# A change to a kernel

A Trainium2 kernel in raw Bass. Each change is traced through the code before it is run; then its result is given, and at the end why.

## The inputs

From the reference program:

~~~python
kernel_name = 'mk_flamingo_gated_d1_seqx_r8_f64d92'
~~~

The reference program's inputs, by name, type and shape:

~~~text
x: float32 [32, 128, 128]
itok_S_0_31: int32 [128]
ctx_1024: float32 [32, 128, 128]
g_xattn: float32 [1]
g_ffn: float32 [1]
L0_ffn_router_W: float32 [128, 15]
L0_ffn_router_b: float32 [15]
L0_ffn_sW1: float32 [128, 128]
L0_ffn_sb1: float32 [128]
L0_ffn_sW2: float32 [128, 128]
L0_ffn_sb2: float32 [128]
L0_ffn_eW1: float32 [15, 128, 128]
L0_ffn_eb1: float32 [15, 128]
L0_ffn_eW2: float32 [15, 128, 128]
L0_ffn_eb2: float32 [15, 128]
~~~

## The kernel

This version passes the check below. Parts that the changes do not touch are left out, as marked.

~~~python
import numpy as np
import concourse.bass as bass
from concourse import mybir
from contextlib import ExitStack
F32 = mybir.dt.float32
F32R = mybir.dt.float32r
I32 = mybir.dt.int32
ALU = mybir.AluOpType
ACT = mybir.ActivationFunctionType
AX = mybir.AxisListType
EPS = 1e-5
TOPK = 3
def count(chunk, per, plus=0):
    k, r = chunk
    return k * (2 * per) + (r * per + plus)
def count_slot(chunk, per):
    k, r = chunk
    return k * per + ((r // 2 + 1) * per)
def held(eng, name, value):
    if isinstance(value, int):
        return value
    reg = eng.alloc_register(name)
    eng.reg_mov(reg, value)
    return reg
def before(chunk, n=1):
    return (chunk[0], chunk[1] - n)
def after(chunk):
    return (chunk[0], chunk[1] + 1)
def gated_moe_block(nc, x, itok, ctx_w, g_xattn, g_ffn, router_W, router_b, sW1, sb1, sW2, sb2,
                    eW1, eb1, eW2, eb2, out):
    NB, S, D = x.shape
    NMAT = ctx_w.shape[0]
    E = router_W.shape[1]
    NE = E + 1
    Q = 4
    TI = 4
    CS = Q * TI
    C = CS * NB
    NCHUNK = S // CS
    P = 128
    H = sW1.shape[1]
    assert D == P and H == P and NB == 32 and NCHUNK % 2 == 0
    NZ = 4
    NT = 8
    LAG = 5
    A_USUAL = dict(N1=0, T1=3, XT=3, CR=5, AX=6, S2=7, RS=9, NM=10, N2=10)
    B_USUAL = dict(T2=0, H2=0, LO=1, RT=2, SH=3, EX=3, CH=4, T3=7, CG=7)
    TY, YC, AY = 6, LAG - 1, 7
    def plan(c, last=NCHUNK):
        one, two = after(c), after(after(c))
        return [(one, B_USUAL)] * (last > 1) + [(two, A_USUAL)] * (last > 2)
    CTX_LOADS = 4
    CTX_BEFORE = 4
    CG = 4
    GROUP = [range(0, 3), range(3, 7), range(7, 11), range(11, 15)]
    PADK = TOPK + 5
    EW = E + 5
    DVE_LO = [1, 6, 10, 15]
    POOL_LO = [u for u in range(NE) if u not in DVE_LO]
    def lo_count(chunk, u, mine):
        return count(chunk, len(mine), len([v for v in mine if v <= u]))
    ctx = ExitStack()
    with ctx:
        def sb(name, shape, dt=F32):
            return ctx.enter_context(nc.sbuf_tensor(name, shape, dt))
        def ps(name, shape):
            return ctx.enter_context(nc.psum_tensor(name, shape, F32))
        def sem(name):
            return ctx.enter_context(nc.semaphore(name))
        scratch = nc.dram_tensor("gates_scratch", (NCHUNK, E, C), F32, kind="Internal").ap()
        ident = sb("ident", [P, P])
        ctxT = sb("ctxT", [P, NMAT, P])
        W1h, W1l = sb("W1h", [P, NE, H], F32R), sb("W1l", [P, NE, H], F32R)
        W2h, W2l = sb("W2h", [P, NE, D], F32R), sb("W2l", [P, NE, D], F32R)
        W2n = sb("W2n", [P, NE, D])
        rWh, rWl = sb("rWh", [P, NE], F32R), sb("rWl", [P, NE], F32R)
        rW = sb("rW", [P, NE])
        rb = sb("rb", [P, E])
        idx_raw, idx_neg, idx = sb("idx_raw", [1, S], I32), sb("idx_neg", [1, S], I32), sb("idx", [1, S], I32)
        gates_in, tg = sb("gates_in", [P, 2]), sb("tg", [P, 2])
        b1rows, b2rows, offrows = sb("b1rows", [NE, H]), sb("b2rows", [NE, D]), sb("offrows", [NE, D])
        b1T, nb1T, offT = sb("b1T", [P, NE]), sb("nb1T", [P, NE]), sb("offT", [P, NE])
        NTILE = NCHUNK * TI
        xs = sb("xs", [P, NTILE, D])
        xn = sb("xn", [P, TI, D])
        xn2 = sb("xn2", [P, TI, D])
        xnT = sb("xnT", [P, TI, P])
        Wg = [sb(f"Wg{p}", [P, CS, P]) for p in range(2)]
        x2h = [sb(f"x2h{p}", [P, C], F32R) for p in range(2)]
        x2l = [sb(f"x2l{p}", [P, C], F32R) for p in range(2)]
        stats1, mv1 = sb("stats1", [P, NTILE, 6]), sb("mv1", [P, NTILE, 2])
        veps1, rstd1, nmr1 = sb("veps1", [P, NTILE]), sb("rstd1", [P, NTILE]), sb("nmr1", [P, NTILE])
        stats2, mv2 = sb("stats2", [P, TI, 6]), sb("mv2", [P, TI, 2])
        veps2, rstd2, nmr2 = sb("veps2", [P, TI]), sb("rstd2", [P, TI]), sb("nmr2", [P, TI])
        mhalf = sb("mhalf", [P, NTILE])
        lg = sb("lg", [P, TI, E])
        ex = sb("ex", [P, TI, E])
        mx, sm, rs = sb("mx", [P, TI]), sb("sm", [P, TI]), sb("rs", [P, TI])
# ... lines 99 to 117 left out
        att = ps("att", [P, C])
        misc = ps("misc", [P, C])
        s_idx, s_gate, s_bias, s_w1, s_w2, s_rw = (sem(n) for n in
            ("idx_loaded", "g_loaded", "bias_loaded", "W1_loaded", "W2_loaded", "router_loaded"))
        s_ctx = [sem(f"ctx_loaded{n}") for n in range(CTX_LOADS)]
        s_x = [sem("x_first_loaded"), sem("x_second_loaded"), sem("x_rest_loaded")]
        s_wg = [sem(f"gathered{p}") for p in range(2)]
        s_scr = sem("gates_written")
        s_cwb = [sem(f"gates_spread{g}") for g in range(CG)]
        s_out = [sem(f"out_stored{p}") for p in range(2)]
        s_ident, s_idv, s_idxok, s_rwpad, s_tg = (sem(n) for n in
            ("ident_made", "idx_step", "idx_ready", "router_padded", "tanh_ready"))
        s_ctp, s_ctA, s_ctD = sem("ctx_transposed"), sem("ctx_copied_scalar"), sem("ctx_copied_vector")
        s_b1T, s_b1c, s_off, s_offc, s_offT, s_offr = (sem(n) for n in
            ("b1_transposed", "b1_copied", "off_summed", "off_copied", "off_transposed", "off_ready"))
        s_whi, s_wlo, s_w2lo, s_wrest = (sem(n) for n in ("W_hi_made", "W1_lo_made", "W2_lo_made", "rW_split"))
        s_zero = sem("zeros_set")
        s_fill, s_mh = sem("fillers_set"), sem("minus_half_set")
# ... lines 136 to 139 left out
        s_t1, s_e1, s_att, s_x1, s_t2, s_x2h, s_x2l = (sem(n) for n in
            ("xn_transposed", "xnT_copied", "att_done", "x1_ready", "xn2_transposed", "x2_hi", "x2_lo"))
        s_lg, s_lb, s_mx, s_sub, s_exp, s_sm, s_rc, s_pr, s_top, s_low, s_mr, s_cw = (sem(n) for n in
            ("logits", "logits_biased", "logit_max", "logits_shifted", "exps", "exp_sum", "exp_sum_inv",
             "probs", "top8", "top3", "top_removed", "gates"))
        s_t3, s_cwT = sem("gates_transposed"), sem("gatesT_copied")
        s_z, s_a, s_hi, s_loP, s_loD, s_h2 = (sem(n) for n in
            ("z_done", "t_ready", "t_hi", "t_lo_pool", "t_lo_vector", "y_added"))
        s_y, s_ys, s_t4, s_fin = (sem(n) for n in ("y_done", "y_copied", "y_transposed", "out_ready"))
        block = ctx.enter_context(nc.Block())
        LOOPS = (NCHUNK - 4) // 2
        TAIL = [(LOOPS, 1), (LOOPS, 2), (LOOPS, 3)]
        def load_x(eng, c0, c1, loaded):
            for q in range(Q):
                rows = x.rearrange("b (c q i) d -> q b c (i d)", q=Q, i=TI)[q, :, c0:c1, :]
                eng.dma_start(xs[32 * q:32 * q + 32, c0 * TI:c1 * TI, :].rearrange("p (c i) d -> p c (i d)", i=TI),
                              rows).then_inc(loaded, 16)
        @block.sync
        def _(sp):
            def matrices_of(c):
                k, r = c
                return nc.values_load_multi_w_load_instructions(
                    idx[0:1, bass.ds(k * (2 * CS) + r * CS, CS)], engines=(sp.engine,), min_val=0, max_val=NMAT - 1,
                    skip_runtime_bounds_check_because="brought into range on the chip")[1]
            def gather(c, at, own=range(CS)):
                k, r = c
                if r >= 3 and own[0] == 0:
                    sp.wait_ge(s_att, count(before(c, 2), 1, 1))
                if r == 1:
                    sp.wait_ge(s_ctA, NMAT // TI // 2)
                    sp.wait_ge(s_ctD, NMAT // TI // 2)
                for n in own:
                    sp.dma_start(Wg[r % 2][:, n, :],
                                 ctxT[:, bass.ds(at[n], 1), :].rearrange("p a o -> p (a o)"))\
                      .then_inc(s_wg[r % 2], 16)
            def write_gates(c):
                k, r = c
                sp.wait_ge(s_cwT, count(c, 1, 1))
                sp.dma_start(scratch[bass.ds(k * 2 + r, 1), :, :].rearrange("a e c -> (a e) c"),
                             cwT[r % 2][0:E, :]).then_inc(s_scr, 16)
            def spread_gates(c, groups=range(CG)):
                k, r = c
                if groups[0] == 0:
                    written = held(sp, f"written{r}", count(c, 16, 16))
                used = [held(sp, f"used{r}_{g}", count(before(c), NE, GROUP[g][-1] + 2)) if r >= 1 else 0
                        for g in groups]
                if r == 0:
                    sp.wait_ge(s_wlo, 2)
                    sp.wait_ge(s_ctp, NMAT // TI)
                if groups[0] == 0:
                    sp.wait_ge(s_scr, written)
                for g, u in zip(groups, used):
                    es = GROUP[g]
                    if r >= 1:
                        sp.wait_ge(s_a, u)
                    src = scratch[bass.ds(k * 2 + r, 1), es[0]:es[-1] + 1, :].rearrange("a e c -> (a e c)")
                    sp.dma_start(cwB[:, es[0]:es[-1] + 1, :].rearrange("p e c -> p (e c)"),
                                 src.partition_broadcast(P)).then_inc(s_cwb[g], 16)
            def store(c):
                k, r = c
                sp.wait_ge(s_fin, count(c, 1, 1))
                for q in range(Q):
                    rows = out[:, bass.ds(k * (2 * CS) + (r * CS + TI * q), TI), :]
                    sp.dma_start(rows.rearrange("b i d -> b (i d)"),
                                 ob[r % 2][32 * q:32 * q + 32, :, :].rearrange("p i d -> p (i d)"))\
                      .then_inc(s_out[r % 2], 16)
            per = NMAT // CTX_LOADS
            for n in range(CTX_LOADS):
                sp.dma_start(ctxn[:, n * per:(n + 1) * per, :],
                             ctx_w[n * per:(n + 1) * per].rearrange("m o d -> o m d")).then_inc(s_ctx[n], 16)
            sp.dma_start(W1n[:, 0, :], sW1).then_inc(s_w1, 16)
            sp.dma_start(W1n[:, 1:NE, :], eW1.rearrange("e d h -> d e h")).then_inc(s_w1, 16)
            load_x(sp, 1, 2, s_x[1])
            load_x(sp, 2, NCHUNK, s_x[2])
            sp.dma_start(W2n[:, 0, :], sW2).then_inc(s_w2, 16)
            sp.dma_start(W2n[:, 1:NE, :], eW2.rearrange("e h d -> h e d")).then_inc(s_w2, 16)
            sp.wait_ge(s_idxok, 1)
            gather((0, 1), matrices_of((0, 1)))
            at = matrices_of((0, 2))
# ... lines 219 to 234 left out
            beside((0, 0))
            with sp.Fori(0, LOOPS) as k:
                for r in (1, 2):
                    beside((k, r))
# ... lines 239 to 242 left out
            for p in range(2):
                sp.wait_ge(s_out[p], 16 * Q * (NCHUNK // 2))
        @block.gpsimd
        def _(pool):
            pool.memset(ident[:, :], 0.0).then_inc(s_ident, 1)
            pool.wait_ge(s_ident, 1)
            pool.affine_select(out=ident[:, :], in_=ident[:, :], compare_op=ALU.not_equal, fill=1.0,
                               base=0, pattern=[[-1, P]], channel_multiplier=1).then_inc(s_ident, 1)
            pool.memset(cw[:, :, E:NE], 1.0).then_inc(s_fill, 1)
            pool.memset(pr[:, :, E:EW], -1.0).then_inc(s_fill, 1)
            pool.memset(mhalf[:, :], -0.5).then_inc(s_mh, 1)
            pool.memset(xnT0[:, :, :, :], 0.0).then_inc(s_zero, 1)
            pool.wait_ge(s_mh, 1)
            def rsqrt(veps, rstd, ve, rsd, turn):
                pool.wait_ge(ve, turn)
                pool.tensor_tensor(rstd, veps, mhalf[:, 0:veps.shape[-1]], ALU.pow).then_inc(rsd, 1)
            rsqrt(veps1[:, 0:TI], rstd1[:, 0:TI], s_ve, s_rs1, 1)
            rsqrt(veps1[:, TI:2 * TI], rstd1[:, TI:2 * TI], s_ve, s_rs1, 2)
            rsqrt(veps2[:, :], rstd2[:, :], s_ve2, s_rs2, 1)
            half = NE // 2
            for m in range(2):
                pool.wait_ge(s_whi, m + 3)
                sl = slice(m * half, (m + 1) * half)
                pool.tensor_tensor(W2l[:, sl, :], W2n[:, sl, :], W2h[:, sl, :].bitcast(F32),
                                   ALU.subtract).then_inc(s_w2lo, 1)
            rsqrt(veps2[:, :], rstd2[:, :], s_ve2, s_rs2, 2)
            rsqrt(veps1[:, 2 * TI:NTILE], rstd1[:, 2 * TI:NTILE], s_ve, s_rs1, 3)
            def experts(c, todo):
                for u in range(NE):
                    for f, at in todo:
                        if at.get("RS") == u:
                            rsqrt(veps2[:, :], rstd2[:, :], s_ve2, s_rs2, count(f, 1, 1))
                    if u not in POOL_LO:
                        continue
                    n = u % NT
                    pool.wait_ge(s_hi, count(c, NE, u + 1))
                    if c[1] > 0 or u >= NT:
                        pool.wait_ge(s_h2, count(c, NE, u + 1 - NT))
                    pool.tensor_tensor(tl[n][:, :], t[n], th[n][:, :].bitcast(F32),
                                       ALU.subtract).then_inc(s_loP, 1)
            experts((0, 0), plan((0, 0)))
            with pool.Fori(0, LOOPS) as k:
                for r in (1, 2):
                    experts((k, r), plan((k, r)))
            for n, c in enumerate(TAIL):
                experts(c, plan(c, len(TAIL) - n))
        @block.tensor
        def _(pe):
            def product(ps_out, wh, wl, xh, xl, start, stop, inc=None):
                nc.tensor.matmul(ps_out, wh, xh, start=start, stop=False)
                nc.tensor.matmul(ps_out, wh, xl, start=False, stop=False)
                return nc.tensor.matmul(ps_out, wl, xh, start=False, stop=stop)
            def transpose_xn(c):
                if c[1] > 1:
                    pe.wait_ge(s_x2h, count(c, 1))
                    pe.wait_ge(s_x2l, count(c, 1))
                elif c[1] == 1:
                    pe.wait_ge(s_e1, 1)
                pe.wait_ge(s_xn, count(c, 2, 2))
                for i in range(TI):
                    mm = nc.tensor.transpose(tp[:, i * P:(i + 1) * P], xn[:, i, :], ident[:, :])
                mm.then_inc(s_t1, 1)
            def cross(c):
                pe.wait_ge(s_e1, count(c, 1, 1))
                if c[1] % 2:
                    pe.wait_ge(s_wg[1], count_slot(c, 16 * CS))
                else:
                    pe.wait_ge(s_wg[0], count_slot(before(c, 2), 16 * CS))
                pe.wait_ge(s_x1, count(c, 1))
                if c[1] > 1:
                    pe.wait_ge(s_cwT, count(before(c), 1))
                for i in range(TI):
                    for q in range(Q):
                        mm = nc.tensor.matmul(att[32 * q:32 * q + 32, i * D:(i + 1) * D],
                                              xnT[:, i, 32 * q:32 * q + 32], Wg[c[1] % 2][:, TI * q + i, :],
                                              start=True, stop=True)
                mm.then_inc(s_att, 1)
            def cross_first():
                pe.wait_ge(s_e1, 1)
                pe.wait_ge(s_ctA, NMAT // TI // 2)
                pe.wait_ge(s_ctD, NMAT // TI // 2)
                for i in range(TI):
                    for q in range(Q):
                        mm = nc.tensor.matmul(att[:, i * D:(i + 1) * D], xnT0[:, i, q, :],
                                              ctxT[:, bass.ds(at[TI * q + i], 1), :].rearrange("p a o -> p (a o)"),
                                              start=q == 0, stop=q == Q - 1)
                mm.then_inc(s_att, 1)
            def transpose_xn2(c):
                if c[1] == 0:
                    pe.wait_ge(s_e1, 2)
                pe.wait_ge(s_xn2, count(c, 2, 2))
                for i in range(TI):
                    mm = nc.tensor.transpose(tp[:, i * P:(i + 1) * P], xn2[:, i, :], ident[:, :])
                mm.then_inc(s_t2, 1)
            def router(c):
                p = c[1] % 2
                pe.wait_ge(s_x2h, count(c, 1, 1))
                pe.wait_ge(s_x2l, count(c, 1, 1))
                if c[1] == 0:
                    pe.wait_ge(s_wrest, 2)
                if c[1] > 2:
                    pe.wait_ge(s_fin, count(before(c, 2), 1))
                for i in range(TI):
                    sl = slice(i * P, (i + 1) * P)
                    mm = product(misc[:, i * NE:(i + 1) * NE], x2h[p][:, sl], x2l[p][:, sl],
                                 rWh[:, :], rWl[:, :], True, True)
                mm.then_inc(s_lg, 1)
            def transpose_gates(c, more=True):
                pe.wait_ge(s_cw, count(c, 1, 1))
                if more:
                    pe.wait_ge(s_x1, count(c, 1, 2))
                for i in range(TI):
                    mm = nc.tensor.transpose(att[0:NE, i * P:(i + 1) * P], cw[:, i, :], ident[:, :])
                mm.then_inc(s_t3, 1)
            def first(c, u):
                p = c[1] % 2
                if u == 0:
                    pe.wait_ge(s_x2l, count(c, 1, 1))
                if c[1] > 0 or u >= NZ:
                    pe.wait_ge(s_a, count(c, NE, u + 1 - NZ))
                product(z[u % NZ][:, :], W1h[:, u, :], W1l[:, u, :], x2h[p][:, :], x2l[p][:, :],
                        True, True).then_inc(s_z, 1)
            def second(c, u):
                n = u % NT
                if u == 0 and c[1] > 0:
                    pe.wait_ge(s_ys, count(c, 1))
                pe.wait_ge(s_hi, count(c, NE, u + 1))
                if u in POOL_LO:
                    pe.wait_ge(s_loP, lo_count(c, u, POOL_LO))
                else:
                    pe.wait_ge(s_loD, lo_count(c, u, DVE_LO))
                product(y[:, :], W2h[:, u, :], W2l[:, u, :], th[n][:, :], tl[n][:, :],
                        u == 0, False).then_inc(s_h2, 1)
            def finish_y(c):
                nc.tensor.matmul(y[:, :], offrows[:, :], cwT[c[1] % 2][:, :], start=False, stop=True)\
                  .then_inc(s_y, 1)
            def transpose_y(c, logits_of):
                pe.wait_ge(s_ys, count(c, 1, 1))
                pe.wait_ge(s_lb, count(logits_of, 1, 1))
                for i in range(TI):
                    mm = nc.tensor.transpose(misc[:, i * P:(i + 1) * P], ysb[:, i * P:(i + 1) * P], ident[:, :])
                mm.then_inc(s_t4, 1)
            def transpose_ctx(m):
                pe.wait_ge(s_ctx[m * CTX_LOADS * TI // NMAT], 16)
                if m >= NZ:
                    pe.wait_ge(s_ctD if m % 2 else s_ctA, (m - NZ) // 2 + 1)
                for i in range(TI):
                    mm = nc.tensor.transpose(z[m % NZ][:, i * P:(i + 1) * P], ctxn[:, m * TI + i, :], ident[:, :])
                mm.then_inc(s_ctp, 1)
            pe.wait_ge(s_ident, 2)
            for m in range(CTX_BEFORE):
                transpose_ctx(m)
            transpose_xn((0, 0))
            for m in range(CTX_BEFORE, NMAT // TI):
                transpose_ctx(m)
            pe.wait_ge(s_bias, 64)
            nc.tensor.transpose(misc[:, 0:NE], b1rows[:, :], ident[0:NE, 0:NE]).then_inc(s_b1T, 1)
            pe.wait_ge(s_idxok, 1)
            at = nc.values_load_multi_w_load_instructions(
                idx[0:1, 0:CS], engines=(pe.engine,), min_val=0, max_val=NMAT - 1,
                skip_runtime_bounds_check_because="brought into range on the chip")[1]
            cross_first()
            transpose_xn((0, 1))
            transpose_xn2((0, 0))
            pe.wait_ge(s_b1c, 2)
            router((0, 0))
            cross((0, 1))
            pe.wait_ge(s_w2, 32)
            pe.wait_ge(s_lb, 1)
            for e in range(NE):
                mm = nc.tensor.matmul(misc[:, e:e + 1], W2n[:, (e + 1) % NE, :], b1T[:, e:e + 1], start=True, stop=True)
            mm.then_inc(s_off, 1)
            transpose_gates((0, 0))
            pe.wait_ge(s_wlo, 2)
            def experts(c, todo, left=NCHUNK):
                for u in range(NE):
                    first(c, u)
                    if u == 0 and c[1] == 0:
                        pe.wait_ge(s_offc, 1)
                        nc.tensor.transpose(misc[0:NE, P:2 * P], offT[:, :], ident[:, :]).then_inc(s_offT, 1)
                    if u == LAG - 1 and c[1] == 0:
                        pe.wait_ge(s_offr, 1)
                        pe.wait_ge(s_w2lo, 2)
                    if u >= LAG:
                        second(c, u - LAG)
                    elif c[1] > 0:
                        second(before(c), NE + u - LAG)
                    if u == LAG - 1 and c[1] > 0:
                        finish_y(before(c))
                    for f, at in todo:
                        if at.get("T1") == u:
                            transpose_xn(f)
                        if at.get("CR") == u:
                            cross(f)
                        if at.get("T2") == u:
                            transpose_xn2(f)
                        if at.get("RT") == u:
                            router(f)
                        if at.get("T3") == u:
                            transpose_gates(f, left > 2)
                    if u == TY and c[1] > 0:
                        transpose_y(before(c), after(c) if left > 1 else c)
            experts((0, 0), plan((0, 0)))
            with pe.Fori(0, LOOPS) as k:
                for r in (1, 2):
                    experts((k, r), plan((k, r)))
            for n, c in enumerate(TAIL):
                experts(c, plan(c, len(TAIL) - n), len(TAIL) - n)
            for u in range(NE - LAG, NE):
                second(c, u)
            finish_y(c)
            transpose_y(c, c)
        @block.scalar
        def _(act):
            load_x(act, 0, 1, s_x[0])
            act.dma_start(idx_raw[:, :], itok.rearrange("(a n) -> a n", a=1)).then_inc(s_idx, 16)
            act.dma_start(gates_in[:, 0:1], g_xattn.partition_broadcast(P)).then_inc(s_gate, 16)
            act.dma_start(gates_in[:, 1:2], g_ffn.partition_broadcast(P)).then_inc(s_gate, 16)
            act.dma_start(b1rows[0:E, :], eb1).then_inc(s_bias, 16)
            act.dma_start(b1rows[E:NE, :], sb1.rearrange("(a n) -> a n", a=1)).then_inc(s_bias, 16)
            act.dma_start(b2rows[0:E, :], eb2).then_inc(s_bias, 16)
            act.dma_start(b2rows[E:NE, :], sb2.rearrange("(a n) -> a n", a=1)).then_inc(s_bias, 16)
            act.dma_start(rW[:, 0:E], router_W).then_inc(s_rw, 16)
            act.dma_start(rb[:, :], router_b.partition_broadcast(P)).then_inc(s_rw, 16)
            def norm(c, i0, dst, rstd, nmr, done, dyn):
                k, r = c
                for i in (i0, i0 + 1):
                    at = bass.ds(k * (2 * TI) + (r * TI + i), 1)
                    own = at if dyn else slice(i, i + 1)
                    last = nc.scalar.activation(dst[:, i, :], xs[:, at, :].rearrange("p a d -> p (a d)"),
                                                ACT.Identity, bias=nmr[:, own], scale=rstd[:, own])
                last.then_inc(done, 1)
            def norm1(c, i0):
                norm(c, i0, xn, rstd1, nmr1, s_xn, True)
            def norm2(c, i0):
                norm(c, i0, xn2, rstd2, nmr2, s_xn2, False)
            def copy_xnT(c):
                act.wait_ge(s_t1, count(c, 1, 1))
                if c[1] > 1:
                    act.wait_ge(s_att, count(c, 1))
                nc.scalar.activation(xnT[:, :, :].rearrange("p i t -> p (i t)"), tp[:, :], ACT.Copy).then_inc(s_e1, 1)
            def hi_x2(c):
                act.wait_ge(s_t2, count(c, 1, 1))
                if c[1] > 1:
                    act.wait_ge(s_z, count(before(c), NE))
                nc.scalar.activation(x2h[c[1] % 2][:, :], tp[:, :], ACT.Copy).then_inc(s_x2h, 1)
            def exps(c):
                act.wait_ge(s_sub, count(c, 1, 1))
                nc.scalar.activation(ex[:, :, :].rearrange("p i e -> p (i e)"),
                                     lg[:, :, :].rearrange("p i e -> p (i e)"), ACT.Exp).then_inc(s_exp, 1)
            def copy_gates(c):
                act.wait_ge(s_t3, count(c, 1, 1))
                if c[1] > 1:
                    act.wait_ge(s_y, count(before(c), 1))
                    act.wait_ge(s_scr, count(before(c), 16))
                nc.scalar.activation(cwT[c[1] % 2][:, :], att[0:NE, :], ACT.Copy).then_inc(s_cwT, 1)
            def copy_y(c):
                act.wait_ge(s_y, count(c, 1, 1))
                if c[1] > 0:
                    act.wait_ge(s_t4, count(c, 1))
                nc.scalar.activation(ysb[:, :], y[:, :], ACT.Copy).then_inc(s_ys, 1)
            def experts(c, todo):
                for u in range(NE):
                    n = u % NT
                    for f, at in todo:
                        if at.get("N1") == u:
                            act.wait_ge(s_t1, count(f, 1))
                        if at.get("N2") == u:
                            act.wait_ge(s_nm2, count(f, 1, 1))
                            act.wait_ge(s_t2, count(f, 1))
                    act.wait_ge(s_a, count(c, NE, u + 1))
                    if c[1] > 0 or u >= NT:
                        act.wait_ge(s_h2, count(c, NE, u + 1 - NT))
                    nc.scalar.activation(th[n][:, :], t[n], ACT.Copy).then_inc(s_hi, 1)
                    for f, at in todo:
                        for half in range(2):
                            if at.get("N1") == u - half:
                                norm1(f, 2 * half)
                            if at.get("N2") == u - half:
                                norm2(f, 2 * half)
                        if at.get("XT") == u:
                            copy_xnT(f)
                        if at.get("H2") == u:
                            hi_x2(f)
                        if at.get("EX") == u:
                            exps(f)
                        if at.get("CG") == u:
                            copy_gates(f)
                    if u == YC and c[1] > 0:
                        copy_y(before(c))
            def copy_ctx(m):
                act.wait_ge(s_ctp, m + 1)
                nc.scalar.activation(ctxT[:, m * TI:(m + 1) * TI, :].rearrange("p m o -> p (m o)"), z[m % NZ][:, :],
                                     ACT.Copy).then_inc(s_ctA, 1)
            def hi_weights(raw, hi, loaded):
                half = NE // 2
                act.wait_ge(loaded, 32)
                for m in range(2):
                    sl = slice(m * half, (m + 1) * half)
                    nc.scalar.activation(hi[:, sl, :].rearrange("p e h -> p (e h)"),
                                         raw[:, sl, :].rearrange("p e h -> p (e h)"), ACT.Copy).then_inc(s_whi, 1)
            act.wait_ge(s_gate, 32)
            nc.scalar.activation(tg[:, :], gates_in[:, :], ACT.Tanh).then_inc(s_tg, 1)
            for m in range(0, CTX_BEFORE, 2):
                copy_ctx(m)
            act.wait_ge(s_nm1, 1)
            norm1((0, 0), 0)
            norm1((0, 0), 2)
            for m in range(CTX_BEFORE, NMAT // TI, 2):
                copy_ctx(m)
            act.wait_ge(s_t1, 1)
            act.wait_ge(s_zero, 1)
            for q in range(Q):
                own = slice(32 * q, 32 * q + 32)
                last = nc.scalar.activation(xnT0[:, :, q, own], tp[:, :].rearrange("p (i t) -> p i t", i=TI)[:, :, own],
                                            ACT.Copy)
            last.then_inc(s_e1, 1)
            hi_weights(W1n, W1h, s_w1)
            act.wait_ge(s_nm1, 2)
            act.wait_ge(s_t1, 1)
            norm1((0, 1), 0)
            norm1((0, 1), 2)
            copy_xnT((0, 1))
            act.wait_ge(s_nm2, 1)
            norm2((0, 0), 0)
            norm2((0, 0), 2)
            hi_x2((0, 0))
            hi_weights(W2n, W2h, s_w2)
            exps((0, 0))
            copy_gates((0, 0))
# ... lines 573 to 585 left out
        def _(dve):
            def means(stats, mv, veps, first, n, bn, ag, ve, turn, filled=False):
                if filled:
                    dve.wait_ge(s_fill, 2)
                dve.wait_ge(bn, turn)
                for i in range(first, first + n):
                    last = nc.vector.bn_aggr(mv[:, i, :], stats[:, i, :])
                last.then_inc(ag, 1)
                dve.wait_ge(ag, turn)
                nc.vector.tensor_scalar_add(veps[:, first:first + n], mv[:, first:first + n, 1], EPS).then_inc(ve, 1)
            def shifts(mv, rstd, nmr, first, n, rsd, nm, turn):
                dve.wait_ge(rsd, turn)
                nc.vector.scalar_tensor_tensor(nmr[:, first:first + n], mv[:, first:first + n, 0], -1.0,
                                               rstd[:, first:first + n], ALU.mult, ALU.mult).then_inc(nm, 1)
            def stats1_of(first, n, turn, last=True):
                dve.wait_ge(s_x[turn - 1], 16 * Q)
                for i in range(first, first + n):
                    bn = nc.vector.bn_stats(stats1[:, i, :], xs[:, i, :])
                if last:
                    bn.then_inc(s_bn, 1)
            def x_of(c, i=0, n=TI):
                k, r = c
                return xs[:, bass.ds(k * (2 * TI) + (r * TI + i), n), :].rearrange("p i d -> p (i d)")
            def add_cross(c):
                dve.wait_ge(s_att, count(c, 1, 1))
                if c[1] > 0:
                    dve.wait_ge(s_xn, count(c, 2, 2))
                nc.vector.scalar_tensor_tensor(x_of(c), att[:, :], tg[:, 0:1], x_of(c), ALU.mult, ALU.add)\
                  .then_inc(s_x1, 1)
            def stats2_of(c, i0):
                for i in (i0, i0 + 1):
                    last = nc.vector.bn_stats(stats2[:, i, :], x_of(c, i, 1))
                last.then_inc(s_bn2, 1)
            def lo_x2(c):
                p = c[1] % 2
                dve.wait_ge(s_x2h, count(c, 1, 1))
                nc.vector.tensor_tensor(x2l[p][:, :], tp[:, :], x2h[p][:, :].bitcast(F32),
                                        ALU.subtract).then_inc(s_x2l, 1)
            def over_experts(a):
                return a[:, :].unsqueeze(2).to_broadcast([P, TI, E])
            def shift_logits(c):
                dve.wait_ge(s_lg, count(c, 1, 1))
                if c[1] > 0:
                    dve.wait_ge(s_exp, count(c, 1))
                nc.vector.tensor_tensor(lg[:, :, :], misc[:, 0:TI * NE].rearrange("p (i e) -> p i e", i=TI)[:, :, 0:E],
                                        rb[:, :].unsqueeze(1).to_broadcast([P, TI, E]), ALU.add).then_inc(s_lb, 1)
                dve.wait_ge(s_lb, count(c, 1, 1))
                nc.vector.reduce_max(mx[:, :], lg[:, :, :], AX.X).then_inc(s_mx, 1)
                dve.wait_ge(s_mx, count(c, 1, 1))
                nc.vector.tensor_tensor(lg[:, :, :], lg[:, :, :], over_experts(mx), ALU.subtract).then_inc(s_sub, 1)
            def choose(c):
                dve.wait_ge(s_exp, count(c, 1, 1))
                nc.vector.reduce_sum(sm[:, :], ex[:, :, :], AX.X).then_inc(s_sm, 1)
                dve.wait_ge(s_sm, count(c, 1, 1))
                nc.vector.reciprocal(rs[:, :], sm[:, :]).then_inc(s_rc, 1)
                dve.wait_ge(s_rc, count(c, 1, 1))
# ... lines 642 to 655 left out
                if c[1] > 0:
                    dve.wait_ge(s_t3, count(c, 1))
                nc.vector.tensor_tensor(cw[:, :, 0:E], pr[:, :, 0:E], rest[:, :, 0:E], ALU.subtract).then_inc(s_cw, 1)
            def add_y(c):
                k, r = c
                p = r % 2
                dve.wait_ge(s_t4, count(c, 1, 1))
                if r >= 2:
                    dve.wait_ge(s_out[p], count_slot(before(c, 2), 16 * Q))
                nc.vector.scalar_tensor_tensor(ob[p][:, :, :].rearrange("p i d -> p (i d)"), misc[:, :], tg[:, 1:2],
                                               x_of(c), ALU.mult, ALU.add).then_inc(s_fin, 1)
            def scale(c, u):
                n = u % NT
                k, r = c
                dve.wait_ge(s_z, count(c, NE, u + 1))
                if r > 0 or u >= NT:
                    v = (u - NT) % NE
                    of = c if u >= NT else before(c)
                    dve.wait_ge(s_hi, count(c, NE, u + 1 - NT))
                    if v in POOL_LO:
                        dve.wait_ge(s_loP, lo_count(of, v, POOL_LO))
                    else:
                        dve.wait_ge(s_loD, lo_count(of, v, DVE_LO))
                if u == 0:
                    nc.vector.tensor_scalar(t[n], z[u % NZ][:, :], nb1T[:, 0:1], None, ALU.max).then_inc(s_a, 1)
                    return
                for g, es in enumerate(GROUP):
                    if es[0] == u - 1:
                        dve.wait_ge(s_cwb[g], count(c, 16, 16))
                nc.vector.scalar_tensor_tensor(t[n], z[u % NZ][:, :], nb1T[:, u:u + 1],
                                               cwB[:, u - 1, :], ALU.max, ALU.mult).then_inc(s_a, 1)
            def low(c, u):
                n = u % NT
                dve.wait_ge(s_hi, count(c, NE, u + 1))
                if c[1] > 0 or u >= NT:
                    dve.wait_ge(s_h2, count(c, NE, u + 1 - NT))
                nc.vector.tensor_tensor(tl[n][:, :], t[n], th[n][:, :].bitcast(F32),
                                        ALU.subtract).then_inc(s_loD, 1)
            def aggregate2(c, turn):
                dve.wait_ge(s_fill, 2)
                dve.wait_ge(s_bn2, turn)
                for i in range(TI):
                    last = nc.vector.bn_aggr(mv2[:, i, :], stats2[:, i, :])
                last.then_inc(s_ag2, 1)
                dve.wait_ge(s_ag2, count(c, 1, 1))
                nc.vector.tensor_scalar_add(veps2[:, :], mv2[:, :, 1], EPS).then_inc(s_ve2, 1)
            def experts(c, todo):
                turn = 0
                for u in range(NE):
                    for f, at in todo:
                        if at.get("S2") == u:
                            turn = held(dve, f"ln2_turn{f[1]}", count(f, 2, 2))
                            if at["AX"] < u:
                                dve.wait_ge(s_x1, count(f, 1, 1))
                    scale(c, u)
                    if u == 0 and c[1] == 0:
                        dve.wait_ge(s_offT, 1)
                        nc.vector.tensor_tensor(offrows[:, :], misc[0:NE, P:2 * P], b2rows[:, :], ALU.add)\
                          .then_inc(s_offr, 1)
                    if u - 1 in DVE_LO:
                        low(c, u - 1)
                    for f, at in todo:
                        if at.get("AX") == u:
                            add_cross(f)
                            if at["S2"] == u:
                                dve.wait_ge(s_x1, count(f, 1, 1))
                        if at.get("S2") == u:
                            stats2_of(f, 0)
                        if at.get("S2") == u - 1:
                            stats2_of(f, 2)
                            aggregate2(f, turn)
                        if at.get("NM") == u:
                            shifts(mv2, rstd2, nmr2, 0, TI, s_rs2, s_nm2, count(f, 1, 1))
                        if at.get("LO") == u:
                            lo_x2(f)
                        if at.get("SH") == u:
                            shift_logits(f)
                        if at.get("CH") == u:
                            choose(f)
                    if u == AY and c[1] > 0:
                        add_y(before(c))
                if NE - 1 in DVE_LO:
                    low(c, NE - 1)
            dve.wait_ge(s_idx, 16)
            nc.vector.tensor_scalar(idx_neg[:, :], idx_raw[:, :], 0.0, float(NMAT), ALU.is_lt, ALU.mult).then_inc(s_idv, 1)
            dve.wait_ge(s_idv, 1)
            nc.vector.tensor_tensor(idx_raw[:, :], idx_raw[:, :], idx_neg[:, :], ALU.add).then_inc(s_idv, 1)
            dve.wait_ge(s_idv, 2)
            nc.vector.tensor_scalar(idx[:, :], idx_raw[:, :], 0.0, float(NMAT - 1), ALU.max, ALU.min).then_inc(s_idxok, 1)
            def copy_ctx(m):
                dve.wait_ge(s_ctp, m + 1)
                nc.vector.tensor_copy(ctxT[:, m * TI:(m + 1) * TI, :].rearrange("p m o -> p (m o)"), z[m % NZ][:, :])\
                  .then_inc(s_ctD, 1)
            for m in range(1, CTX_BEFORE, 2):
                copy_ctx(m)
            stats1_of(0, TI, 1)
            means(stats1, mv1, veps1, 0, TI, s_bn, s_ag, s_ve, 1)
            shifts(mv1, rstd1, nmr1, 0, TI, s_rs1, s_nm1, 1)
            for m in range(CTX_BEFORE + 1, NMAT // TI, 2):
                copy_ctx(m)
            nc.vector.memset(rW[:, E:NE], 0.0).then_inc(s_rwpad, 1)
            dve.wait_ge(s_rwpad, 1)
            dve.wait_ge(s_rw, 32)
            nc.vector.tensor_copy(rWh[:, :], rW[:, :]).then_inc(s_wrest, 1)
            dve.wait_ge(s_wrest, 1)
            nc.vector.tensor_tensor(rWl[:, :], rW[:, :], rWh[:, :].bitcast(F32), ALU.subtract).then_inc(s_wrest, 1)
            dve.wait_ge(s_b1T, 1)
            nc.vector.tensor_copy(b1T[:, :], misc[:, 0:NE]).then_inc(s_b1c, 1)
            nc.vector.tensor_scalar(nb1T[:, 0:1], misc[:, E:NE], -1.0, None, ALU.mult)
            nc.vector.tensor_scalar(nb1T[:, 1:NE], misc[:, 0:E], -1.0, None, ALU.mult).then_inc(s_b1c, 1)
            stats1_of(TI, TI, 2)
            means(stats1, mv1, veps1, TI, TI, s_bn, s_ag, s_ve, 2)
            half = NE // 2
            for m in range(2):
                dve.wait_ge(s_whi, m + 1)
                sl = slice(m * half, (m + 1) * half)
                nc.vector.tensor_tensor(W1l[:, sl, :], W1n[:, sl, :], W1h[:, sl, :].bitcast(F32),
                                        ALU.subtract).then_inc(s_wlo, 1)
            shifts(mv1, rstd1, nmr1, TI, TI, s_rs1, s_nm1, 2)
            dve.wait_ge(s_tg, 1)
            dve.wait_ge(s_xn, 2)
            add_cross((0, 0))
# ... lines 778 to 782 left out
            split = 5 * TI
            stats1_of(2 * TI, split - 2 * TI, 3, False)
            lo_x2((0, 0))
            stats1_of(split, NTILE - split, 3)
            dve.wait_ge(s_fill, 2)
            shift_logits((0, 0))
            choose((0, 0))
            add_cross((0, 1))
            dve.wait_ge(s_x1, 2)
            stats2_of((0, 1), 0)
            stats2_of((0, 1), 2)
            aggregate2((0, 1), 4)
            means(stats1, mv1, veps1, 2 * TI, NTILE - 2 * TI, s_bn, s_ag, s_ve, 3)
            shifts(mv2, rstd2, nmr2, 0, TI, s_rs2, s_nm2, 2)
            dve.wait_ge(s_off, 1)
            nc.vector.tensor_copy(offT[:, :], misc[:, 0:NE]).then_inc(s_offc, 1)
            shifts(mv1, rstd1, nmr1, 2 * TI, NTILE - 2 * TI, s_rs1, s_nm1, 3)
            experts((0, 0), plan((0, 0)))
            with dve.Fori(0, LOOPS) as k:
                for r in (1, 2):
                    experts((k, r), plan((k, r)))
            for n, c in enumerate(TAIL):
                experts(c, plan(c, len(TAIL) - n))
            add_y(c)
_INS = ['x', 'itok_S_0_31', 'ctx_1024', 'g_xattn', 'g_ffn', 'L0_ffn_router_W', 'L0_ffn_router_b', 'L0_ffn_sW1',
        'L0_ffn_sb1', 'L0_ffn_sW2', 'L0_ffn_sb2', 'L0_ffn_eW1', 'L0_ffn_eb1', 'L0_ffn_eW2', 'L0_ffn_eb2']
def kernel(**inputs):
# ... lines 810 to 812 left out
    from concourse.bass_utils import run_bass_kernel_spmd as _run
    nc = _bacc.Bacc("TRN2", target_bir_lowering=False, num_devices=1)
    arrays, args = {}, []
    for name in _INS:
        a = _np.ascontiguousarray(inputs[name])
        arrays[f"in_{name}"] = a
        args.append(nc.dram_tensor(f"in_{name}", a.shape, _mybir.dt.from_np(a.dtype), kind="ExternalInput").ap())
    x = arrays["in_x"]
    out = nc.dram_tensor("out_dram", x.shape, _mybir.dt.from_np(x.dtype), kind="ExternalOutput").ap()
# ... lines 822 to 825 left out
~~~

## The check

Each version is built for the chip and then run in the instruction-level simulator with its race detector on. The run must end, and the outputs must be finite and agree with the reference within bounds. A version can fail by a data race, a semaphore race, a deadlock, NaN or inf, wrong values, a read of memory that it has not written, or a refusal by the build. The simulator fills memory that was never written with NaN and refuses most reads of bytes that still belong to an earlier tile. The race detector takes semaphore waits and drains, with what follows from them, as order. Queue order serves between TensorE's matmuls and transposes, except in the row-tile case below; on another engine it does not order a compute instruction's write after an earlier compute instruction's read, whatever the distance. It also counts as data races, when nothing orders them, two engines on one PSUM bank and 32-partition quadrant, reads included; two matmuls from different row tiles of one tiling mode into one bank and quadrant; and two Pool instructions in which different Q7 cores both read or both write the same 16 partitions, the cores being counted from each operand's start partition. A wait on an engine's compute instruction covers its earlier compute instructions. Most reads of SBUF or PSUM bytes last written under another tensor's name are refused, padding included.

## Change 1, to the kernel above

~~~diff
--- before.py
+++ after.py
@@ -50,9 +50,9 @@
         one, two = after(c), after(after(c))
         return [(one, B_USUAL)] * (last > 1) + [(two, A_USUAL)] * (last > 2)
     CTX_LOADS = 4
-    CTX_BEFORE = 4
+    CTX_PE, CTX_ACT, CTX_DVE = 6, 4, 2
     CG = 4
-    GROUP = [range(0, 3), range(3, 7), range(7, 11), range(11, 15)]
+    GROUP = [range(0, 2), range(2, 6), range(6, 10), range(10, 15)]
     PADK = TOPK + 5
     EW = E + 5
     DVE_LO = [1, 6, 10, 15]
@@ -73,7 +73,7 @@
         W1h, W1l = sb("W1h", [P, NE, H], F32R), sb("W1l", [P, NE, H], F32R)
         W2h, W2l = sb("W2h", [P, NE, D], F32R), sb("W2l", [P, NE, D], F32R)
         W2n = sb("W2n", [P, NE, D])
-        rWh, rWl = sb("rWh", [P, NE], F32R), sb("rWl", [P, NE], F32R)
+        rWs = sb("rWs", [P, 2, NE], F32R)
         rW = sb("rW", [P, NE])
         rb = sb("rb", [P, E])
         idx_raw, idx_neg, idx = sb("idx_raw", [1, S], I32), sb("idx_neg", [1, S], I32), sb("idx", [1, S], I32)
@@ -149,8 +149,8 @@
         block = ctx.enter_context(nc.Block())
         LOOPS = (NCHUNK - 4) // 2
         TAIL = [(LOOPS, 1), (LOOPS, 2), (LOOPS, 3)]
-        def load_x(eng, c0, c1, loaded):
-            for q in range(Q):
+        def load_x(eng, c0, c1, loaded, quarters=range(Q)):
+            for q in quarters:
                 rows = x.rearrange("b (c q i) d -> q b c (i d)", q=Q, i=TI)[q, :, c0:c1, :]
                 eng.dma_start(xs[32 * q:32 * q + 32, c0 * TI:c1 * TI, :].rearrange("p (c i) d -> p c (i d)", i=TI),
                               rows).then_inc(loaded, 16)
@@ -203,6 +203,7 @@
                     sp.dma_start(rows.rearrange("b i d -> b (i d)"),
                                  ob[r % 2][32 * q:32 * q + 32, :, :].rearrange("p i d -> p (i d)"))\
                       .then_inc(s_out[r % 2], 16)
+            load_x(sp, 0, 1, s_x[0], range(0, 2))
             per = NMAT // CTX_LOADS
             for n in range(CTX_LOADS):
                 sp.dma_start(ctxn[:, n * per:(n + 1) * per, :],
@@ -344,8 +345,10 @@
                     pe.wait_ge(s_fin, count(before(c, 2), 1))
                 for i in range(TI):
                     sl = slice(i * P, (i + 1) * P)
-                    mm = product(misc[:, i * NE:(i + 1) * NE], x2h[p][:, sl], x2l[p][:, sl],
-                                 rWh[:, :], rWl[:, :], True, True)
+                    nc.tensor.matmul(misc[:, i * 2 * NE:(i + 1) * 2 * NE], x2h[p][:, sl],
+                                     rWs[:, :, :].rearrange("p h e -> p (h e)"), start=True, stop=False)
+                    mm = nc.tensor.matmul(misc[:, i * 2 * NE:i * 2 * NE + NE], x2l[p][:, sl], rWs[:, 0, :],
+                                          start=False, stop=True)
                 mm.then_inc(s_lg, 1)
             def transpose_gates(c, more=True):
                 pe.wait_ge(s_cw, count(c, 1, 1))
@@ -378,7 +381,7 @@
                   .then_inc(s_y, 1)
             def transpose_y(c, logits_of):
                 pe.wait_ge(s_ys, count(c, 1, 1))
-                pe.wait_ge(s_lb, count(logits_of, 1, 1))
+                pe.wait_ge(s_lb, count(logits_of, 2, 2))
                 for i in range(TI):
                     mm = nc.tensor.transpose(misc[:, i * P:(i + 1) * P], ysb[:, i * P:(i + 1) * P], ident[:, :])
                 mm.then_inc(s_t4, 1)
@@ -390,10 +393,10 @@
                     mm = nc.tensor.transpose(z[m % NZ][:, i * P:(i + 1) * P], ctxn[:, m * TI + i, :], ident[:, :])
                 mm.then_inc(s_ctp, 1)
             pe.wait_ge(s_ident, 2)
-            for m in range(CTX_BEFORE):
+            for m in range(CTX_PE):
                 transpose_ctx(m)
             transpose_xn((0, 0))
-            for m in range(CTX_BEFORE, NMAT // TI):
+            for m in range(CTX_PE, NMAT // TI):
                 transpose_ctx(m)
             pe.wait_ge(s_bias, 64)
             nc.tensor.transpose(misc[:, 0:NE], b1rows[:, :], ident[0:NE, 0:NE]).then_inc(s_b1T, 1)
@@ -407,17 +410,19 @@
             pe.wait_ge(s_b1c, 2)
             router((0, 0))
             cross((0, 1))
-            pe.wait_ge(s_w2, 32)
-            pe.wait_ge(s_lb, 1)
-            for e in range(NE):
-                mm = nc.tensor.matmul(misc[:, e:e + 1], W2n[:, (e + 1) % NE, :], b1T[:, e:e + 1], start=True, stop=True)
-            mm.then_inc(s_off, 1)
             transpose_gates((0, 0))
             pe.wait_ge(s_wlo, 2)
+            def offsets():
+                pe.wait_ge(s_w2, 32)
+                pe.wait_ge(s_lb, 2)
+                for e in range(NE):
+                    mm = nc.tensor.matmul(misc[:, e:e + 1], W2n[:, (e + 1) % NE, :], b1T[:, e:e + 1], start=True, stop=True)
+                mm.then_inc(s_off, 1)
             def experts(c, todo, left=NCHUNK):
                 for u in range(NE):
                     first(c, u)
-                    if u == 0 and c[1] == 0:
+                    if u == 1 and c[1] == 0:
+                        offsets()
                         pe.wait_ge(s_offc, 1)
                         nc.tensor.transpose(misc[0:NE, P:2 * P], offT[:, :], ident[:, :]).then_inc(s_offT, 1)
                     if u == LAG - 1 and c[1] == 0:
@@ -454,8 +459,8 @@
             transpose_y(c, c)
         @block.scalar
         def _(act):
-            load_x(act, 0, 1, s_x[0])
             act.dma_start(idx_raw[:, :], itok.rearrange("(a n) -> a n", a=1)).then_inc(s_idx, 16)
+            load_x(act, 0, 1, s_x[0], range(2, Q))
             act.dma_start(gates_in[:, 0:1], g_xattn.partition_broadcast(P)).then_inc(s_gate, 16)
             act.dma_start(gates_in[:, 1:2], g_ffn.partition_broadcast(P)).then_inc(s_gate, 16)
             act.dma_start(b1rows[0:E, :], eb1).then_inc(s_bias, 16)
@@ -541,14 +546,12 @@
                     sl = slice(m * half, (m + 1) * half)
                     nc.scalar.activation(hi[:, sl, :].rearrange("p e h -> p (e h)"),
                                          raw[:, sl, :].rearrange("p e h -> p (e h)"), ACT.Copy).then_inc(s_whi, 1)
-            act.wait_ge(s_gate, 32)
-            nc.scalar.activation(tg[:, :], gates_in[:, :], ACT.Tanh).then_inc(s_tg, 1)
-            for m in range(0, CTX_BEFORE, 2):
+            for m in range(0, CTX_ACT, 2):
                 copy_ctx(m)
             act.wait_ge(s_nm1, 1)
             norm1((0, 0), 0)
             norm1((0, 0), 2)
-            for m in range(CTX_BEFORE, NMAT // TI, 2):
+            for m in range(CTX_ACT, NMAT // TI, 2):
                 copy_ctx(m)
             act.wait_ge(s_t1, 1)
             act.wait_ge(s_zero, 1)
@@ -557,6 +560,8 @@
                 last = nc.scalar.activation(xnT0[:, :, q, own], tp[:, :].rearrange("p (i t) -> p i t", i=TI)[:, :, own],
                                             ACT.Copy)
             last.then_inc(s_e1, 1)
+            act.wait_ge(s_gate, 32)
+            nc.scalar.activation(tg[:, :], gates_in[:, :], ACT.Tanh).then_inc(s_tg, 1)
             hi_weights(W1n, W1h, s_w1)
             act.wait_ge(s_nm1, 2)
             act.wait_ge(s_t1, 1)
@@ -627,9 +632,12 @@
                 dve.wait_ge(s_lg, count(c, 1, 1))
                 if c[1] > 0:
                     dve.wait_ge(s_exp, count(c, 1))
-                nc.vector.tensor_tensor(lg[:, :, :], misc[:, 0:TI * NE].rearrange("p (i e) -> p i e", i=TI)[:, :, 0:E],
+                parts = misc[:, 0:TI * 2 * NE].rearrange("p (i h e) -> p i h e", i=TI, h=2)
+                nc.vector.tensor_tensor(lg[:, :, :], parts[:, :, 0, 0:E],
                                         rb[:, :].unsqueeze(1).to_broadcast([P, TI, E]), ALU.add).then_inc(s_lb, 1)
-                dve.wait_ge(s_lb, count(c, 1, 1))
+                dve.wait_ge(s_lb, count(c, 2, 1))
+                nc.vector.tensor_tensor(lg[:, :, :], lg[:, :, :], parts[:, :, 1, 0:E], ALU.add).then_inc(s_lb, 1)
+                dve.wait_ge(s_lb, count(c, 2, 2))
                 nc.vector.reduce_max(mx[:, :], lg[:, :, :], AX.X).then_inc(s_mx, 1)
                 dve.wait_ge(s_mx, count(c, 1, 1))
                 nc.vector.tensor_tensor(lg[:, :, :], lg[:, :, :], over_experts(mx), ALU.subtract).then_inc(s_sub, 1)
@@ -709,6 +717,8 @@
                                 dve.wait_ge(s_x1, count(f, 1, 1))
                     scale(c, u)
                     if u == 0 and c[1] == 0:
+                        dve.wait_ge(s_off, 1)
+                        nc.vector.tensor_copy(offT[:, :], misc[:, 0:NE]).then_inc(s_offc, 1)
                         dve.wait_ge(s_offT, 1)
                         nc.vector.tensor_tensor(offrows[:, :], misc[0:NE, P:2 * P], b2rows[:, :], ALU.add)\
                           .then_inc(s_offr, 1)
@@ -746,19 +756,19 @@
                 dve.wait_ge(s_ctp, m + 1)
                 nc.vector.tensor_copy(ctxT[:, m * TI:(m + 1) * TI, :].rearrange("p m o -> p (m o)"), z[m % NZ][:, :])\
                   .then_inc(s_ctD, 1)
-            for m in range(1, CTX_BEFORE, 2):
-                copy_ctx(m)
             stats1_of(0, TI, 1)
             means(stats1, mv1, veps1, 0, TI, s_bn, s_ag, s_ve, 1)
+            for m in range(1, CTX_DVE, 2):
+                copy_ctx(m)
             shifts(mv1, rstd1, nmr1, 0, TI, s_rs1, s_nm1, 1)
-            for m in range(CTX_BEFORE + 1, NMAT // TI, 2):
+            for m in range(CTX_DVE + 1, NMAT // TI, 2):
                 copy_ctx(m)
             nc.vector.memset(rW[:, E:NE], 0.0).then_inc(s_rwpad, 1)
             dve.wait_ge(s_rwpad, 1)
             dve.wait_ge(s_rw, 32)
-            nc.vector.tensor_copy(rWh[:, :], rW[:, :]).then_inc(s_wrest, 1)
+            nc.vector.tensor_copy(rWs[:, 0, :], rW[:, :]).then_inc(s_wrest, 1)
             dve.wait_ge(s_wrest, 1)
-            nc.vector.tensor_tensor(rWl[:, :], rW[:, :], rWh[:, :].bitcast(F32), ALU.subtract).then_inc(s_wrest, 1)
+            nc.vector.tensor_tensor(rWs[:, 1, :], rW[:, :], rWs[:, 0, :].bitcast(F32), ALU.subtract).then_inc(s_wrest, 1)
             dve.wait_ge(s_b1T, 1)
             nc.vector.tensor_copy(b1T[:, :], misc[:, 0:NE]).then_inc(s_b1c, 1)
             nc.vector.tensor_scalar(nb1T[:, 0:1], misc[:, E:NE], -1.0, None, ALU.mult)
@@ -794,8 +804,6 @@
             aggregate2((0, 1), 4)
             means(stats1, mv1, veps1, 2 * TI, NTILE - 2 * TI, s_bn, s_ag, s_ve, 3)
             shifts(mv2, rstd2, nmr2, 0, TI, s_rs2, s_nm2, 2)
-            dve.wait_ge(s_off, 1)
-            nc.vector.tensor_copy(offT[:, :], misc[:, 0:NE]).then_inc(s_offc, 1)
             shifts(mv1, rstd1, nmr1, 2 * TI, NTILE - 2 * TI, s_rs1, s_nm1, 3)
             experts((0, 0), plan((0, 0)))
             with dve.Fori(0, LOOPS) as k:
~~~

### Trace

1. Hunks in order.
- CTX_BEFORE becomes CTX_PE=6, CTX_ACT=4, CTX_DVE=2; GROUP is regrouped, which touches s_cwb, cwB and s_a counts.
- rWh and rWl become one F32R tensor rWs [P,2,NE].
- load_x takes quarters; SP loads quarters 0-1 and Activation 2-3, all on s_x[0]. The idx load moves ahead on Activation.
- router does two matmuls per tile into misc, 2*NE columns each tile.
- transpose_y waits on s_lb with two increments per chunk; shift_logits makes two adds.
- The offset matmuls move into PE experts at u==1, and the offT copy into DVE experts at u==0.
- Tanh (tg, s_tg) moves later on Activation.
- Context copies are reordered on DVE.

2. Sizes. GROUP covers 15 experts, so E=15 and NE=16. itok is brought to 0..NMAT-1 and the input name suggests NMAT=32, giving NMAT//TI=8. rWs takes 2*16*4=128 bytes per partition, as the two old tensors did.

3. Does the context start deadlock? PE issues m=0..5 first: m=4 waits `s_ctA` >= 1, m=5 `s_ctD` >= 1. ACT copies 0 and 2 before `act.wait_ge(s_nm1, 1)`, so s_ctA reaches 1 freely. DVE copies 1 after stats1 and means, which need only x loads; its wait is s_ctp 2, met by the unblocked m=1. Then shifts needs Pool's rsqrt, which waits s_ve, already given. PE transpose_xn waits s_xn 2, from norm1 after s_nm1. m=6 needs s_ctA 2 (ACT copy 2, before the norm) and m=7 s_ctD 2 (DVE copy 3, after shifts; ctp 4 is done). ACT 4, 6 and DVE 5, 7 follow. No cycle.
Bank reuse: z[0] is overwritten by m=4 after copy 0, z[1] by m=5 after copy 1, z[2] and z[3] likewise. Parities are kept: ACT even, DVE odd. Closed by `(m - NZ) // 2 + 1`.

4. Split x load. Is a wait met by a partial set of increments? Four DMAs give 64, and `dve.wait_ge(s_x[turn - 1], 16 * Q)` asks for all 64. Quarters 0,1 and 2,3 are disjoint partitions. ACT's norm1 reads xs only after s_nm1, which follows the DVE wait. Closed.

5. GROUP. The waits `es[0] == u - 1` fall at u=1, 3, 7, 11. Slices 0-1, 2-5, 6-9, 10-14 cover all 15. The refill guard is `GROUP[g][-1] + 2`: group 0 gives 3 increments of s_a, that is u=0..2, and u=2 reads expert 1, the last of the group. Group 3 gives 16. Right. The timing in beside is left out; the guards are computed in spread_gates.

6. Router arithmetic. Tile i writes misc columns 32i..32i+31, four tiles to 128 of 512. The first matmul overwrites with start=True: h=0 holds x2h·rWhi, h=1 x2h·rWlo. The second adds x2l·rWhi onto columns 32i..32i+15, whose bits were just set. The next tile's start clears bank bits, not data, by the Trainium skill's PSUM page, and tile i is already complete. The lower 16 columns carry stop=False only; that page says the last flag has no observable effect on hardware. The sum is the old three products. Both operands are F32R, and s_wrest 2 covers both halves of rWs.

7. shift_logits. `parts[:, :, 0, 0:E]` has shape [P,4,15], matching lg. The second add has one PSUM input and lg in SBUF, legal for VectorE by the PSUM page. It waits count(c,2,1)= 4k+2r+1. For (0,0) this is 1, for (0,1) 3, for (k,2) 4k+5; two increments per chunk agree. reduce_max waits count(c,2,2). The first write into lg waits s_exp of the previous chunk. Closed.

8. Can PE overwrite misc under the second add? transpose_y waits count(logits_of,2,2), so both reads are done: for c=(0,1), after(c)=(0,2) gives 6, three chunks. In the tail's last chunk, logits_of is c itself. offsets waits s_lb 2, both adds of (0,0). Router of later chunks waits s_x2l, incremented by DVE after its earlier add_y, and a wait covers earlier instructions of that engine; the s_fin wait remains too.

9. Moved offsets: does a cycle form? DVE scale(0,0) needs s_z 1, writes t[0], then waits s_off. PE after first(0): T2 at u=0 waits s_xn2 4 for (0,1). Its s_nm2 2 comes from DVE before experts; the ACT norm2((0,1)) is not printed, and no later slot in plan((0,0)) holds it, so it must lie in the left-out lines before ACT's experts. Then first(0,1), u<NZ, has no s_a wait. offsets waits s_w2 32 (issued early by SP) and s_lb 2 (done before). s_off goes up, DVE copies offT, PE waits s_offc, transposes, DVE waits s_offT and makes offrows. No loop.

10. Does a PE write hit misc while DVE reads offT or offrows? The offT transpose waits s_offc, so the copy is finished. The next misc writer is router((0,1)) at u=2; it waits s_x2l 2, incremented by lo_x2 at DVE u=1, behind the offrows add. The wait covers that read. second((0,0),0) comes at u=5, and the s_offr wait at u=4 stays ahead of finish_y.

11. What did the removed DVE wait on s_off protect? It ordered DVE after PE's read of W2n. t is declared in left-out lines, so an overlap of t with W2n cannot be checked; W2n is printed as its own `sb("W2n", ...)`. offT now is written after s_off as before. transpose_gates((0,0)) keeps its s_cw and s_x1 waits. b1T was already covered by s_b1c 2.

12. Tanh. tg is read by add_cross((0,0)) after `dve.wait_ge(s_tg, 1)`. DVE earlier waits s_whi 1 and 2, which ACT gives after the tanh; ACT's path to the tanh needs s_ctp, s_nm1, s_t1, s_zero and s_gate, none held by DVE at that point. No deadlock.

13. Weighing. No printed line fails. The riskiest access is the shared misc bank around the moved offset work, closed by `pe.wait_ge(s_offc, 1)` and the router's s_x2l wait; the residue is the unseen placement of t and the unprinted norm2. A pass is forecast.

Verdict before the run: it passes the check (chance of passing: 86 in 100).

### Result

The version passed the check.

## Why change 1 passed

A near version deadlocked:

~~~text
DeadlockException: Deadlock detected!
simulate(): machine quiescent with 48 timeline(s) still parked — deadlock:
  core 0 I-1053: parked on SemWait { wait: SyncWait { sync_type: semaphore, id: 178, ant_name: Some("t_hi"), wait_mode: sem_ge_imm, wait_value: Some(3), wait_reg: None }, receive_overhead_ns: 35 }
  core 0 I-1629: parked on SemWait { wait: SyncWait { sync_type: semaphore, id: 161, ant_name: Some("x2_lo"), wait_mode: sem_ge_imm, wait_value: Some(2), wait_reg: None }, receive_overhead_ns: 29 }
[cut]
~~~

From that version to this one (the hunks that bear on the fault; 12 others are left out):

~~~diff
--- before.py
+++ after.py
@@ -419,5 +422,5 @@
                 for u in range(NE):
                     first(c, u)
-                    if u == NZ - 1 and c[1] == 0:
+                    if u == 1 and c[1] == 0:
                         offsets()
                         pe.wait_ge(s_offc, 1)
~~~

The weak point is the offset exchange, now inside the first expert chunk. DVE at u=0 runs `dve.wait_ge(s_off, 1)` and cannot reach `lo_x2`, scheduled by `LO=1`, until PE has issued `offsets()`. PE at u=2 (`RT=2`) runs `router((0,1))`, which waits `s_x2l` at 2, and `lo_x2((0,1))` is what raises it to 2. So `offsets()` must precede the router in PE's order. `if u == 1 and c[1] == 0:` does that: `first` at u=0 and u=1 needs no s_a (both below `NZ`), `s_lb` reached 2 before DVE entered experts, and PE then reaches the router with DVE released.

The near version has `if u == NZ - 1 and c[1] == 0:`, that is u=3. PE stops in the router at u=2, DVE stops at u=0, and each needs the other. The parked wait on "x2_lo" at 2 is likely that router. The wait on "t_hi" at 3 is likely Pool at u=2: only `scale` at u=0 has raised s_a, so Activation can give t_hi just once.

The deciding rule comes from the code: an engine stopped at a wait issues none of its later instructions. The message shows the result. The pass was simulated; a chip run is not run.

The trace in hindsight. The forecast was right. Steps 9 and 10 together decided it: step 9 walked the offset exchange and found "No loop", and step 10 gave the fact that makes it true, the router at u=2 waiting for `s_x2l` 2 from `lo_x2` at DVE u=1. Step 9 did not say that an `offsets()` behind the router would deadlock.

Step 6 is false in "The lower 16 columns carry stop=False only": the second matmul writes columns 32i..32i+15 with `stop=True`, and it is columns 32i+16..32i+31 that see only `stop=False`.

Step 2's NMAT=32 is a guess from an input name. Step 9's norm2((0,1)) and step 11's place of t rest on left-out lines; the pass settles both for the simulator.

To carry over. When a handshake between two engines is moved into a scheduled loop, list every wait the responder meets before its reply, and check that none needs work which the requester does only after the handshake.
